# A change to a kernel

A Trainium2 kernel in raw Bass. Each change is traced through the code before it is run; then its result is given, and at the end why.

## The inputs

From the reference program:

~~~python
kernel_name = 'mk_prb_d1_jaxref_r8_e1c067'
~~~

The reference program's inputs, by name, type and shape:

~~~text
L0_attn_x: float32 [16, 256, 128]
L0_attn_Wq: float32 [128, 128]
L0_attn_bq: float32 [128]
L0_attn_Wk: float32 [128, 128]
L0_attn_bk: float32 [128]
L0_attn_Wv: float32 [128, 128]
L0_attn_bv: float32 [128]
L0_attn_gamma: float32 [128]
L0_attn_beta: float32 [128]
L0_ffn_rms_weight: float32 [128]
L0_ffn_gate_w: float32 [8, 128]
L0_ffn_w1: float32 [8, 448, 128]
L0_ffn_w2: float32 [8, 128, 448]
L0_ffn_w3: float32 [8, 448, 128]
~~~

## The kernel

This version passes the check below. Parts that the changes do not touch are left out, as marked.

~~~python
from contextlib import ExitStack
import concourse.bass as bass
from concourse import mybir
ALU = mybir.AluOpType
ACT = mybir.ActivationFunctionType
AXX = mybir.AxisListType.X
F32 = mybir.dt.float32
BF16 = mybir.dt.bfloat16
I32 = mybir.dt.int32
U32 = mybir.dt.uint32
P = 128
B, T, C = 16, 256, 128
NT = B * T // P
H, DH = 16, 8
NEG = -(2.0 ** 32)
SCALE = 1.0 / float(DH) ** 0.5
CH = 4
CT = NT // CH
HALF = NT // 2
PAIRS = [(0, 0), (1, 1), (2, 0), (0, 1), (1, 0), (0, 2)]
Q_RUNS = [(0, 0, 3), (3, 0, 2), (5, 0, 1)]
K_RUNS = 2
KROW = len(PAIRS) * DH
MROW = KROW + 1
ROWS = MROW + 2
HIGH12 = 0xFFFFF000
E_, I_ = 8, 448
IQ = I_ // 4
# ... lines 29 to 31 left out
SQRT_SEED = 532369198.0
class When:
    def __init__(self, turn, r, span):
        self.turn, self.r, self.span = turn, r, span
        self.par = r % 2
        whole = isinstance(turn, int) and turn == 0
        self.first = whole and r < 2
        self.first4 = whole and r < 4
        self.zero = whole and r == 0
    def number(self):
        return self.turn * self.span + self.r
    def all(self, per, k):
        return self.turn * (self.span * per) + (self.r * per + k)
    def before(self, per, k=None, n=1):
        return self.turn * (self.span * per) + ((self.r - n) * per + (per if k is None else k))
    def two_before(self, per, k):
        return self.before(per, k, 2)
    def own(self, per, back=0):
        return self.turn * (self.span // 2 * per) + ((self.r - back) // 2 + 1) * per
    def own4(self, per):
        return self.turn * per + per
def build(nc, x, wq, bq, wk, bk, wv, bv, gamma, beta, rms_w, gate_wt, w13, w2t, out, dbg):
    with ExitStack() as ctx:
        def sb(name, shape, dt=F32):
            return ctx.enter_context(nc.sbuf_tensor(name, shape, dt))
        def sem(name):
            return ctx.enter_context(nc.semaphore(name))
# ... lines 59 to 63 left out
        y_tok = nc.dram_tensor("y_tok", (2 * B * T + NM * ST, C), F32).ap()
        X = sb("X", [P, NT, C])
        XN = sb("XN", [P, NT, C])
        Z = sb("Z", [P, NT, C])
        XNT = sb("XNT", [C, NT * P])
        tmp = sb("tmp", [P, 2, 5, CT * C])
        quo, qhi, qlo, phh, plh = ([tmp[:, i, k, :].rearrange("p (t c) -> p t c", c=C) for i in range(2)]
                                   for k in range(5))
        flat = tmp[:].rearrange("p a k n -> p (a k n)")
        half = [flat[:, h * HALF * C:(h + 1) * HALF * C] for h in range(2)]
# ... lines 74 to 80 stand in the diff
        wq_s, wk_s, wv_s = sb("wq_s", [C, C]), sb("wk_s", [C, C]), sb("wv_s", [C, C])
        bq_s, bk_s, rmsw_s = sb("bq_s", [C, 1]), sb("bk_s", [C, 1]), sb("rmsw_s", [C, 1])
        gate_s, gatew = sb("gate_s", [C, 8]), sb("gatew", [C, 8])
        bv_s = sb("bv_s", [1, C])
        gam_b, bet_b = sb("gam_b", [P, C]), sb("bet_b", [P, C])
        ident, identb = sb("ident", [P, P]), sb("identb", [P, P], BF16)
        ones1 = sb("ones1", [1, P])
        zero, tick = sb("zero", [P, 1]), sb("tick", [P, 1])
        onesb = sb("onesb", [1, 2, T], BF16)
        mq = sb("mq", [P, 4, P], BF16)
        mk = sb("mk", [P, 4, P], BF16)
        mrow = sb("mrow", [NT, P], BF16)
# ... lines 93 to 95 left out
        part = [sb(f"part{i}", [P, 2, 3, T], BF16) for i in range(2)]
        QA2 = [sb(f"QA{i}", [P, H, T], BF16) for i in range(2)]
        KA2 = [sb(f"KA{i}", [P, H, T], BF16) for i in range(2)]
        QA, KA = ([pair[i // 2][64 * (i % 2):64 * (i % 2) + ROWS] for i in range(4)] for pair in (QA2, KA2))
        VA = [sb(f"VA{i}", [P, 2, H, 32]) for i in range(2)]
# ... lines 101 to 108 left out
        logit = sb("logit", [P, NT, 8])
# ... lines 110 to 119 left out
        tiles, ends, base = sb("tiles", [P, E_]), sb("ends", [P, E_]), sb("base", [P, E_])
# ... lines 121 to 133 left out
        lnr, lns = VA[0][:, 1].rearrange("p (s h) d -> p s (h d)", s=2)[:, :, 0:C], [sb(f"lns{i}", [P, 2]) for i in range(5)]
        E0 = ctx.enter_context(nc.psum_tensor("E0", [P, 4, T], F32))
        E1 = ctx.enter_context(nc.psum_tensor("E1", [P, 4, P], F32))
        MX = [ctx.enter_context(nc.psum_tensor(f"MX{i}", [P, 512], F32)) for i in range(2)]
        PV = ctx.enter_context(nc.psum_tensor("PV", [P, 2, T], F32))
        TR = ctx.enter_context(nc.psum_tensor("TR", [P, H, 32], F32))
        MI = ctx.enter_context(nc.psum_tensor("MI", [P, 512], F32))
        x_in = [sem(f"x_in{c}") for c in range(2)]
        w_in, c_in = sem("w_in"), sem("c_in")
# ... lines 143 to 155 stand in the diff
        a_mt, a_qk, a_p0, a_p1, a_ot = sem("a_mt"), sem("a_qk"), sem("a_p0"), sem("a_p1"), sem("a_ot")
        v_V, v_max, v_O, v_oc = (sem("v_V"), sem("v_max"), sem("v_O"), sem("v_oc"))
        parts_made, m_made = sem("parts_made"), sem("m_made")
        g_rest, v_rest, g_xx = sem("g_rest"), sem("v_rest"), sem("g_xx")
        out_done = sem("out_done")
        zeroed, z_out = sem("zeroed"), sem("z_out")
        v_rrms, g_hn = sem("v_rrms"), sem("g_hn")
        v_rk, v_ln, y_in = sem("v_rk"), sem("v_ln"), [sem(f"y_in{c}") for c in range(4)]
        v_sel, t_rank, v_dlt, a_ex = sem("v_sel"), sem("t_rank"), sem("v_dlt"), sem("a_ex")
        v_slot = sem("v_slot")
        scat = sem("scat")
        slots_in = [sem(f"slots_in{i}") for i in range(4)]
        w_slot = [sem(f"w_slot{i}") for i in range(2)]
        w2_slot = [sem(f"w2_slot{i}") for i in range(2)]
        t_hT, v_hT, t_A, t_G, a_sg, v_uT = sem("t_hT"), sem("v_hT"), sem("t_A"), sem("t_G"), sem("a_sg"), sem("v_uT")
        t_o, a_o, t_eo, v_eo = sem("t_o"), sem("a_o"), sem("t_eo"), sem("v_eo")
        eo_out = [sem(f"eo_out{i}") for i in range(2)]
        g_tick, g_pad = sem("g_tick"), sem("g_pad")
# ... lines 174 to 176 left out
        N_AUG = 16 * (len(Q_RUNS) + K_RUNS + 1)
        def steps(eng, do):
            for t in range(-4, 3):
                do(lambda off: When((t + off) // 4, (t + off) % 4, 4), lambda off: 0 <= t + off < B, t)
            with eng.Fori(0, 2) as j:
                for s in range(3, 7):
                    do(lambda off: When(j + (s + off) // 4, (s + off) % 4, 4), lambda off: True, None)
            for t in range(11, 17):
                do(lambda off: When((t + off) // 4, (t + off) % 4, 4), lambda off: 0 <= t + off < B, t)
        FIRST_OF_DVE = 3
        def tile_steps(eng, do):
            for j in range(-2, 2):
                do(lambda off: When((j + off) // 4, (j + off) % 4, 4), lambda off: 0 <= j + off < NM, None)
# ... lines 190 to 196 stand in the diff
        def _(sp):
            for h in range(2):
                sl = slice(h * HALF, (h + 1) * HALF)
                sp.dma_start(X[:, sl, :], x_v[:, sl, :]).then_inc(x_in[h], 16)
            for dst, src in ((wq_s, wq), (wk_s, wk), (wv_s, wv), (gate_s, gate_wt)):
                sp.dma_start(dst[:], src).then_inc(w_in, 16)
            for dst, src in ((bq_s, bq), (bk_s, bk), (rmsw_s, rms_w)):
                sp.dma_start(dst[:], src.rearrange("(p o) -> p o", o=1)).then_inc(w_in, 16)
            sp.dma_start(bv_s[:], bv.rearrange("(o c) -> o c", o=1)).then_inc(w_in, 16)
            sp.dma_start(gam_b[:], gamma.partition_broadcast(P)).then_inc(w_in, 16)
            sp.dma_start(bet_b[:], beta.partition_broadcast(P)).then_inc(w_in, 16)
            sp.wait_ge(consts, N_CONST)
            for i in range(4):
# ... lines 210 to 212 left out
                for r in range(2):
                    sp.dma_start(KA[i][MROW + r:MROW + r + 1, :, :], minus).then_inc(c_in, 16)
            scr_m = scr_mask.rearrange("t p -> (t p)").rearrange("(o n) -> o n", o=1)
            def do(at, has, t):
# ... lines 217 to 219 left out
                if t == -3:
                    sp.wait_ge(v_mrow, 1)
                    sp.dma_start(scr_mask, mrow[:]).then_inc(mask_out, 16)
                    sp.wait_ge(mask_out, 16)
                if has(2):
# ... lines 225 to 227 left out
                    sp.dma_start(xnt[w.par][:], XNT[:, bass.ds(w.number() * T, T)]).then_inc(xnt_in[w.par], 16)
                if has(3):
                    w = at(3)
                    if not w.first4:
# ... lines 232 to 248 stand in the diff
                    for r in range(2):
                        sp.dma_start(QA[w.r][MROW + r:MROW + r + 1, :, :],
                                     mpart[:, r, :]).then_inc(m_in[w.par], 16)
                if has(4):
                    w = at(4)
                    sp.wait_ge(parts_made, w.all(1, 1))
                    sp.dma_start(scr[w.r].rearrange("s c u t -> u (s c) t"),
                                 part[w.par][:].rearrange("u s c t -> u (s c) t")).then_inc(part_out[w.par], 16)
# ... lines 257 to 259 left out
            def tile(at, has, settled):
                if has(2):
                    w = at(2)
                    expert = sp.value_load(tex[0:1, bass.ds(w.number(), 1)], min_val=0, max_val=E_ - 1)
                    if not w.first4:
                        sp.wait_ge(eo_out[w.par], w.own(32, back=4))
# ... lines 266 to 290 left out
        def _(pool):
# ... lines 292 to 313 left out
            nc.gpsimd.memset(VA[0][:, :, :, DH:DH + 1], 1.0).then_inc(consts, 1)
            nc.gpsimd.memset(VA[1][:, :, :, DH:DH + 1], 1.0).then_inc(consts, 1)
            nc.gpsimd.affine_select(out=ident[:], in_=ident[:], compare_op=ALU.is_equal, fill=0.0, base=0,
                                    pattern=[[-1, P]], channel_multiplier=1).then_inc(consts, 1)
            nc.gpsimd.affine_select(out=mq[:], in_=mq[:], compare_op=ALU.is_ge, fill=NEG, base=0,
                                    pattern=[[0, 4], [-1, P]], channel_multiplier=1).then_inc(consts, 1)
            nc.gpsimd.affine_select(out=mk[:], in_=mk[:], compare_op=ALU.is_ge, fill=NEG, base=0,
                                    pattern=[[0, 4], [1, P]], channel_multiplier=-1).then_inc(consts, 1)
            nc.gpsimd.affine_select(out=tri[:], in_=tri[:], compare_op=ALU.is_gt, fill=0.0, base=0,
# ... lines 323 to 331 stand in the diff
                    nc.gpsimd.tensor_tensor(o[c % 2], qlo[c % 2], st[n][:, sl].unsqueeze(2).broadcast_to([P, CT, C]),
                                            ALU.mult).then_inc(g_prod, 1)
            def do(at, has, t):
                if t is None or t >= FIRST_OF_DVE:
                    return
                if has(1):
                    w = at(1)
                    pool.wait_ge(a_mt, w.all(2, 2))
                    nc.gpsimd.tensor_tensor(mpart[:, 1, :], mfull[:], mpart[:, 0, :], ALU.subtract).then_inc(m_made, 1)
                w = at(4)
                pool.wait_ge(a_qk, w.all(4, 4))
                if not w.zero:
                    pool.wait_ge(parts_made, w.before(1))
                f, pt = qkf[w.par], part[w.par]
                nc.gpsimd.tensor_tensor(rest[:], f[:], pt[:, :, 0, :], ALU.subtract).then_inc(g_rest, 1)
                pool.wait_ge(g_rest, w.all(2, 1))
                nc.gpsimd.tensor_tensor(pt[:, :, 1, :], rest[:], zero[:].unsqueeze(2).broadcast_to([P, 2, T]),
                                        ALU.add).then_inc(g_rest, 1)
# ... lines 350 to 359 left out
            nc.gpsimd.tensor_tensor(HN[:, :, 0:C], XN[:], st["rrms"][:].unsqueeze(2).broadcast_to([P, NT, C]),
                                    ALU.mult).then_inc(g_hn, 1)
            pool.wait_ge(v_slot, 1)
            for i, wt in enumerate((wt1, wt2)):
# ... lines 364 to 367 left out
                nc.gpsimd.tensor_tensor(HN[:, :, C + 1:C + 2], wt[:].unsqueeze(2),
                                        zero[:].unsqueeze(2).broadcast_to([P, NT, 1]), ALU.add).then_inc(g_hn, 1)
                pool.wait_ge(g_hn, 3 + 2 * i)
                for t in range(NT):
                    nc.gpsimd.indirect_dma_start(
                        out=slots, out_offset=bass.IndirectOffsetOnAxis(ap=slot[i][:, t:t + 1], axis=0),
                        in_=HN[:, t, :], in_offset=None).then_inc(scat, 16)
            nc.gpsimd.tensor_tensor(X[:], X[:], XN[:], ALU.add).then_inc(g_xx, 1)
            def tile(at, has, settled):
                if has(-1):
                    w = at(-1)
                    pool.wait_ge(v_eo, w.all(1, 1))
                    nc.gpsimd.tensor_tensor(tick[:], zero[:], zero[:], ALU.add).then_inc(g_tick, 1)
                    for s in range(2):
                        nc.gpsimd.indirect_dma_start(
                            out=y_tok, out_offset=bass.IndirectOffsetOnAxis(
# ... lines 384 to 389 stand in the diff
                for q in range(2 * c, 2 * c + 2):
# ... lines 391 to 416 stand in the diff
                    if not (w.zero and g < 2):
                        act.wait_ge(t_PV, w.all(4, g - 1))
                    nc.scalar.activation(p0[g % 2][:], E0[:], ACT.Exp, scale=SCALE).then_inc(a_p0, 1)
                    act.wait_ge(t_E1, n)
                    nc.scalar.activation(p1[g % 2][:], E1[:], ACT.Exp, scale=SCALE).then_inc(a_p1, 1)
                def out_t(w, g):
# ... lines 423 to 425 left out
                    nc.scalar.copy(ot[w.par][:, g, :], PV[:, 0, :]).then_inc(a_ot, 1)
                if has(0):
                    exps(at(0), 0)
                if has(1):
                    w = at(1)
                    act.wait_ge(t_MT, w.all(1, 1))
                    if not w.zero:
                        act.wait_ge(m_made, w.before(1))
# ... lines 434 to 461 left out
            def tile(at, has, settled):
# ... lines 463 to 469 left out
                if has(0):
# ... lines 471 to 474 left out
                    nc.scalar.copy(oT[w.par], PV[:, 0, :]).then_inc(a_o, 1)
            tile_steps(act, tile)
        @block.vector
        def _(dve):
            seq = [0]
            def link(ins):
                seq[0] += 1
# ... lines 482 to 497 stand in the diff
                    link(nc.vector.reciprocal(u, y))
                    link(STT(v, a, 0.5, u, ALU.mult, ALU.mult))
                    link(STT(y, y, 0.5, v, ALU.mult, ALU.add))
            def root_exact(a, y):
                yh, yl, r, u, v = (st[n][:] for n in ("yh", "yl", "r", "u", "v"))
                link(TS(yh.bitcast(U32), y.bitcast(U32), HIGH12, None, ALU.bitwise_and))
                link(TT(yl, y, yh, ALU.subtract))
                link(TT(r, yh, yh, ALU.mult))
                link(TT(r, a, r, ALU.subtract))
                link(TT(v, yh, yl, ALU.mult))
                link(STT(r, v, -2.0, r, ALU.mult, ALU.add))
                link(TT(v, yl, yl, ALU.mult))
                link(TT(r, r, v, ALU.subtract))
                link(nc.vector.reciprocal(u, y))
                link(STT(r, r, 0.5, u, ALU.mult, ALU.mult))
                link(TT(y, y, r, ALU.add))
# ... lines 514 to 546 stand in the diff
                for i, p in enumerate((phh, qhi, plh, qlo)):
                    if i < 2:
                        dve.wait_ge(a_prod, (2 * c + 1 + i) * CT)
                    else:
                        dve.wait_ge(g_prod, 2 * c + i - 1)
# ... lines 552 to 568 stand in the diff
                                          half[h].rearrange("p (t c) -> p t c", c=C), AXX))
# ... lines 570 to 579 stand in the diff
                    dve.wait_ge(t_MT, w.two_before(1, 1))
                bank = MX[u % 2][:]
                if u < 4:
                    o, i = mx[w.par][:, 0, 4 * u:4 * u + 4], bank.rearrange("p (h k) -> p h k", h=4)
                else:
                    o, i = mx[w.par][:, 1, 2 * u - 8:2 * u - 6], bank.rearrange("p (h k) -> p h k", h=2)
                nc.vector.reduce_max(o, i, AXX).then_inc(v_max, 1)
            def attended(w, blk):
                dve.wait_ge(t_TR, w.all(2, blk + 1))
                tile = w.number() * 2 + blk
                k = blk * 4
                if blk == 0 and not w.zero:
                    dve.wait_ge(v_oc, w.before(8))
                TS(den[:], TR[:, :, DH], 1e-30, None, ALU.max).then_inc(v_oc, 1)
                dve.wait_ge(v_oc, w.all(8, k + 1))
                nc.vector.reciprocal(rden[:], den[:]).then_inc(v_oc, 1)
                dve.wait_ge(v_oc, w.all(8, k + 2))
                TS(den[:], rden[:], st["mask"][:, bass.ds(tile, 1)], None, ALU.mult).then_inc(v_oc, 1)
                dve.wait_ge(v_oc, w.all(8, k + 3))
                z = Z[:, bass.ds(tile, 1), :].rearrange("p o c -> p (o c)")
                TT(z.rearrange("p (h d) -> p h d", h=H), TR[:, :, 0:DH],
                   den[:].unsqueeze(2).broadcast_to([P, H, DH]), ALU.mult).then_inc(v_O, 1)
                dve.wait_ge(v_O, w.all(2, blk + 1))
# ... lines 603 to 608 stand in the diff
                for i in range(2):
                    link(nc.vector.reduce_max(top[i][:], lg, AXX))
                    link(TT(ohs[:], lg, wide_e(top[i][:]), ALU.is_equal))
                    link(TT(ohs[:], ohs[:], rank8[:].unsqueeze(1).broadcast_to([P, NT, E_]), ALU.mult))
                    link(nc.vector.reduce_max(first[:], ohs[:], AXX))
                    link(TT(oh[i][:], ohs[:], wide_e(first[:]), ALU.is_equal))
                    if i == 0:
                        link(STT(lg2[:], oh[0][:], -1e30, lg, ALU.mult, ALU.add))
                        lg = lg2[:]
                TT(sel[:], oh[0][:], oh[1][:], ALU.add).then_inc(v_sel, 1)
                TT(dlt[:], top[1][:], top[0][:], ALU.subtract).then_inc(v_dlt, 1)
            def rank():
                dve.wait_ge(v_rk, 1)
# ... lines 622 to 647 left out
            def do(at, has, t):
# ... lines 649 to 657 left out
                for u in range(12):
# ... lines 659 to 662 left out
                    if u == 5 and t == 1:
                        dve.wait_ge(v_logit, 1)
                        dve.wait_ge(t_rank, 1)
                        nc.vector.tensor_copy(rk[:].rearrange("p k t e -> p (k t e)"), MI[:]).then_inc(v_rk, 1)
                    if u == 5 and has(1) and (t is None or t >= FIRST_OF_DVE):
                        w = at(1)
                        dve.wait_ge(a_mt, w.all(2, 2))
                        dve.wait_ge(m_made, w.before(1))
                        TT(mpart[:, 1, :], mfull[:], mpart[:, 0, :], ALU.subtract).then_inc(m_made, 1)
                if has(4) and (t is None or t >= FIRST_OF_DVE):
                    w = at(4)
                    dve.wait_ge(a_qk, w.all(4, 4))
                    dve.wait_ge(parts_made, w.before(1))
                    f, pt = qkf[w.par], part[w.par]
                    n = 2 * (FIRST_OF_DVE + 4)
                    TT(rest[:], f[:], pt[:, :, 0, :], ALU.subtract).then_inc(v_rest, 1)
                    dve.wait_ge(v_rest, w.all(2, 1 - n))
                    TT(pt[:, :, 1, :], rest[:], zero[:].unsqueeze(2).broadcast_to([P, 2, T]),
# ... lines 681 to 686 stand in the diff
                    rank()
                if t == 2:
# ... lines 689 to 696 stand in the diff
                    dve.wait_ge(v_ln, w.all(N_LN, k[0]))
                tiles = bass.ds(w.number() * 2, 2)
                z = Z[:, tiles, :]
# ... lines 700 to 718 stand in the diff
                dve.wait_ge(a_sg, w.all(2, h + 1))
                dve.wait_ge(t_G, w.all(2, h + 1))
                if not w.first:
                    dve.wait_ge(t_o, w.two_before(1, 1))
                TT(uT[w.par][:, 2 * h:2 * h + 2, :], sg[h], MOE_G[h][0:IQ], ALU.mult).then_inc(v_uT, 1)
            def tile(at, has, settled):
                if has(1):
                    gated(at(1), 0)
                if has(-1):
                    w = at(-1)
                    dve.wait_ge(t_eo, w.all(1, 1))
                    if not w.first:
                        dve.wait_ge(eo_out[w.par], w.own(32, back=2))
                    if not w.zero:
# ... lines 733 to 738 stand in the diff
                    w = at(2)
                    dve.wait_ge(t_hT, w.all(1, 1))
# ... lines 741 to 748 stand in the diff
                dve.wait_ge(y_in[c], 32)
                link(TT(X[:, s, :], X[:, s, :], y1[:, s, :], ALU.add))
                TT(X[:, s, :], X[:, s, :], y2[:, s, :], ALU.add).then_inc(out_done, 1)
        @block.tensor
        def _(pe):
            mm = nc.tensor.matmul
# ... lines 755 to 762 stand in the diff
                        pe.wait_ge(a_turn, q - 1)
                    bank = E0[:, 2 * (q % 2):2 * (q % 2) + 2, :].rearrange("p a (b t) -> p (a b) t", t=P)
# ... lines 765 to 779 stand in the diff
                    pe.wait_ge(v_max, w.all(12, u - 1))
                blk = u // 4 > 0
                n = 2 if blk else 4
                width = 256 if blk else 128
                q0 = 128 if blk else 0
                for i in range(n):
                    h = (2 * (u - 4) if blk else 4 * u) + i
                    mm(bank[:, i * width:(i + 1) * width], q[0:KROW + 1, h, q0:q0 + P], k[0:KROW + 1, h, 0:width],
                       start=(i == 0), stop=False, skip_group_check=True)
                diag = bank[:].rearrange("p (h k) -> p h k", h=n)[:, :, width - P:width]
                mm(diag, identb[:], mq[:, 0:n, :], start=False, stop=True, skip_group_check=True).then_inc(t_MX, 1)
            def exp_scores(w, g):
                q, k = QA[w.r], KA[w.r]
                if g == 0:
                    pe.wait_ge(m_in[w.par], w.own(32))
                if not (w.zero and g == 0):
                    pe.wait_ge(a_p0, w.all(4, g))
                for half in range(2):
# ... lines 798 to 800 left out
                    last = mm(E0[:, 2 * half:2 * half + 2, 0:P], identb[:], mk[:, 0:2, :],
# ... lines 802 to 811 left out
            def weigh(w, g):
# ... lines 813 to 822 left out
                for i in range(4):
                    last = mm(o[32 * i:32 * i + 32, P:T], va[:, 1, 4 * g + i, :], p1[g % 2][:, i, :],
                              start=False, stop=True, skip_group_check=True)
                last.then_inc(t_PV, 1)
            def turn(w, blk):
# ... lines 828 to 831 left out
                for g in range(4):
                    last = nc.tensor.transpose(TR[:, 4 * g:4 * g + 4, :], ot[w.par][:, g, blk * P:(blk + 1) * P], ident[:])
                last.then_inc(t_TR, 1)
            def do(at, has, t):
                def maxima(*units):
# ... lines 837 to 845 stand in the diff
                    w = at(1)
                    if has(3):
                        pe.wait_ge(a_qk, w.all(4, 12))
                    elif has(2):
                        pe.wait_ge(a_qk, w.all(4, 8))
                    else:
                        pe.wait_ge(a_qk, w.all(4, 4))
                    pe.wait_ge(xnt_in[w.par], w.own(16))
                    for s in range(2):
                        mm(MI[:, s * C:(s + 1) * C], xnt[w.par][:, s * P:(s + 1) * P], wv_s[:],
                           start=(s == 0), stop=False, skip_group_check=True)
                        last = mm(MI[:, s * C:(s + 1) * C], ones1[:], bv_s[:], start=False, stop=True,
                                  skip_group_check=True)
                    last.then_inc(t_VB, 1)
                maxima(0, 1)
                if has(1):
# ... lines 862 to 864 left out
                    for blk in range(2):
                        last = nc.tensor.transpose(MI[0:H, blk * P:(blk + 1) * P], mx[w.par][:, blk, :], ident[:])
# ... lines 867 to 874 left out
                if t == 1:
                    pe.wait_ge(v_sel, 1)
                    pe.wait_ge(a_mt, at(1).all(2, 2))
                    s2 = sel[:].rearrange("p t e -> p (t e)")
                    mm(MI[:, 0:T], tri[:], s2, start=True, stop=False, skip_group_check=True)
                    mm(MI[:, T:2 * T], onesm[:], s2, start=False, stop=True, skip_group_check=True).then_inc(t_rank, 1)
                maxima(5)
                if has(0):
                    exp_scores(at(0), 2)
                    weigh(at(0), 1)
# ... lines 885 to 902 stand in the diff
                    weigh(at(0), 2)
                maxima(9, 10)
                if has(0):
# ... lines 906 to 913 left out
            pe.wait_ge(a_mt, 2 * B)
            def hidden(w, h):
# ... lines 916 to 918 left out
                for q in range(2):
                    last = mm(MOE_E0[h][0:IQ, q, :], wt[:, 0, 2 * h + q, :], hT[w.par],
# ... lines 921 to 924 left out
                for q in range(2):
                    last = mm(MOE_G[h][0:IQ, q, :], wt[:, 1, 2 * h + q, :], hT[w.par],
                              start=(q == 0), stop=True, skip_group_check=True)
                last.then_inc(t_G, 1)
            def tile(at, has, settled):
# ... lines 930 to 934 left out
                if has(-1):
# ... lines 936 to 939 left out
                    for s in range(2):
                        last = nc.tensor.transpose(TR[:, 4 * s:4 * s + 4, :], oT[w.par][:, s * P:(s + 1) * P], ident[:])
# ... lines 942 to 944 left out
                if has(2):
# ... lines 946 to 949 left out
                    for s in range(2):
                        last = nc.tensor.transpose(MI[:, s * P:(s + 1) * P], hs[w.r][:, s, 0:C], ident[:])
                    last.then_inc(t_hT, 1)
                if has(0):
# ... lines 954 to 958 left out
                    for q in range(4):
                        last = mm(PV[:, 0, :], w2s[w.par][:, q, :], uT[w.par][:, q, :],
# ... lines 961 to 969 left out
    E, I, D = n["w1"].shape
# ... lines 971 to 989 left out
~~~

## The check

Each version is built for the chip and then run in the instruction-level simulator with its race detector on. The run must end, and the outputs must be finite and agree with the reference within bounds. A version can fail by a data race, a semaphore race, a deadlock, NaN or inf, wrong values, a read of memory that it has not written, or a refusal by the build. The simulator fills memory that was never written with NaN and refuses most reads of bytes that still belong to an earlier tile.

## Change 1, to the kernel above

~~~diff
--- before.py
+++ after.py
@@ -74,7 +74,7 @@
         HN = flat[:, 0:NT * ROW].rearrange("p (t c) -> p t c", c=ROW)
         pad = flat[:, 0:NM * ST // P * ROW].rearrange("p (n c) -> p n c", c=ROW)
         y1, y2 = (flat[:, k * NT * C:(k + 1) * NT * C].rearrange("p (t c) -> p t c", c=C) for k in range(2))
-        lanes = sb("lanes", [P, HALF, 16])
+        lanes = flat[:, 2 * HALF * C:2 * HALF * C + NT * 16].rearrange("p (t l) -> p t l", l=16)
         anew = Z[:].rearrange("p t c -> p (t c)")[:, 0:HALF * C]
         st = {n: sb("st_" + n, [P, NT]) for n in
               ("mean", "a", "y", "u", "v", "yh", "yl", "r", "sdh", "sdl", "rs", "mask", "neg", "rrms")}
@@ -143,13 +143,14 @@
         consts = sem("consts")
         v_chain = sem("v_chain")
         v_xn, v_gw, v_neg = sem("v_xn"), sem("v_gw"), sem("v_neg")
+        v_cen, g_sq, v_rs, a_quo, g_lo = sem("v_cen"), sem("g_sq"), sem("v_rs"), sem("a_quo"), sem("g_lo")
         v_split, a_prod, g_prod = sem("v_split"), sem("a_prod"), sem("g_prod")
         t_turn, a_turn, t_logit, v_logit, a_sq = (sem("t_turn"), sem("a_turn"), sem("t_logit"), sem("v_logit"),
                                                   sem("a_sq"))
         t_neg, v_mrow, mask_out = sem("t_neg"), sem("v_mrow"), sem("mask_out")
         xnt_in = [sem(f"xnt_in{i}") for i in range(2)]
         part_out = [sem(f"part_out{i}") for i in range(2)]
-        aug_in = [sem(f"aug_in{i}") for i in range(2)]
+        aug_in = [sem(f"aug_in{i}") for i in range(4)]
         m_in = [sem(f"m_in{i}") for i in range(2)]
         t_PJ, t_VB, t_MT = sem("t_PJ"), sem("t_VB"), sem("t_MT")
         t_E0, t_E1, t_MX, t_PV, t_TR = sem("t_E0"), sem("t_E1"), sem("t_MX"), sem("t_PV"), sem("t_TR")
@@ -190,7 +191,7 @@
             with eng.Fori(0, B // 2) as i:
                 for s in range(2, 6):
                     do(lambda off: When(i + (s + off) // 4, (s + off) % 4, 4), lambda off: True,
-                       When(i, (s - 2) // 2, 2) if s % 2 == 0 else None)
+                       (When(i, (s - 2) // 2, 2), s % 2))
             for j in range(2 * B + 2, NM + 1):
                 do(lambda off: When((j + off) // 4, (j + off) % 4, 4), lambda off: 0 <= j + off < NM, None)
         @block.sync
@@ -232,17 +233,17 @@
                         sp.wait_ge(t_E1, w.before(4, 4, n=4))
                     mine = scr_m[:, bass.ds(w.number() * T, T)]
                     sp.dma_start(KA[w.r][KROW:KROW + 1, :, :],
-                                 mine.unsqueeze(1).broadcast_to([1, H, T])).then_inc(aug_in[w.par], 16)
+                                 mine.unsqueeze(1).broadcast_to([1, H, T])).then_inc(aug_in[w.r], 16)
                     sp.wait_ge(part_out[w.par], w.own(16))
                     part_rows = [scr[w.r, side].rearrange("c (d h) t -> (c d) h t", d=DH) for side in range(2)]
                     for n, c, k in Q_RUNS:
                         sp.dma_start(QA[w.r][n * DH:(n + k) * DH],
-                                     part_rows[0][c * DH:(c + k) * DH]).then_inc(aug_in[w.par], 16)
+                                     part_rows[0][c * DH:(c + k) * DH]).then_inc(aug_in[w.r], 16)
                     kq = scr[w.r, 1].rearrange("c (d h) t -> c d (h t)", d=DH)
                     sp.dma_start(KA[w.r][0:4 * DH],
                                  part_rows[1][0:2 * DH].unsqueeze(0).broadcast_to([2, 2 * DH, H, T])
-                                 .rearrange("r c h t -> r c (h t)")).then_inc(aug_in[w.par], 16)
-                    sp.dma_start(KA[w.r][4 * DH:6 * DH], kq[0:3:2]).then_inc(aug_in[w.par], 16)
+                                 .rearrange("r c h t -> r c (h t)")).then_inc(aug_in[w.r], 16)
+                    sp.dma_start(KA[w.r][4 * DH:6 * DH], kq[0:3:2]).then_inc(aug_in[w.r], 16)
                 if has(1):
                     w = at(1)
                     sp.wait_ge(m_made, w.all(1, 1))
@@ -323,9 +324,14 @@
                                     pattern=[[1, P]], channel_multiplier=-1).then_inc(consts, 1)
             pool.wait_ge(consts, N_CONST + 6)
             nc.gpsimd.tensor_copy(identb[:], ident[:]).then_inc(consts, 1)
+            pool.wait_ge(v_cen, 1)
+            nc.gpsimd.tensor_tensor(half[0].rearrange("p (t c) -> p t c", c=C), XN[:, 0:HALF, :], XN[:, 0:HALF, :],
+                                    ALU.mult).then_inc(g_sq, 1)
             for c in range(CH):
                 sl = slice(c * CT, (c + 1) * CT)
                 pool.wait_ge(v_split, c + 1)
+                nc.gpsimd.tensor_tensor(qlo[c % 2], quo[c % 2], qhi[c % 2], ALU.subtract).then_inc(g_lo, 1)
+                pool.wait_ge(g_lo, c + 1)
                 for k, (o, n) in enumerate(((plh, "sdh"), (qlo, "sdl"))):
                     if k:
                         pool.wait_ge(g_prod, 2 * c + 1)
@@ -384,6 +390,7 @@
                                 ap=hs[w.r][:, s, C:C + 1].bitcast(I32), axis=0),
                             in_=eo[w.par][:, s, :], in_offset=None).then_inc(eo_out[w.par], 16)
             tile_steps(pool, tile)
+        TRM = TR[0:NT, 0:4, :].rearrange("p a b -> p (a b)")
         @block.scalar
         def _(act):
             def turned(c):
@@ -391,26 +398,47 @@
                     act.wait_ge(t_turn, q + 1)
                     nc.scalar.copy(XNT[:, q * 4 * P:(q + 1) * 4 * P],
                                    E0[:, 2 * (q % 2):2 * (q % 2) + 2, :]).then_inc(a_turn, 1)
-            for c in range(CH):
-                act.wait_ge(v_split, c + 1)
+            def quotient(c):
+                if c == 0:
+                    act.wait_ge(v_rs, 1)
+                if c >= 2:
+                    act.wait_ge(v_xn, c - 1)
+                for t in range(CT):
+                    n = c * CT + t
+                    nc.scalar.activation(quo[c % 2][:, t, :], XN[:, n, :], ACT.Copy,
+                                         scale=st["rs"][:, n:n + 1]).then_inc(a_quo, 1)
+            def products(c):
                 for k, (o, n) in enumerate(((phh, "sdh"), (qhi, "sdl"))):
                     if k:
                         act.wait_ge(a_prod, (2 * c + 1) * CT)
+                        act.wait_ge(g_lo, c + 1)
+                    else:
+                        act.wait_ge(v_split, c + 1)
                     for t in range(CT):
                         nc.scalar.activation(o[c % 2][:, t, :], qhi[c % 2][:, t, :], ACT.Copy,
                                              scale=st[n][:, c * CT + t:c * CT + t + 1]).then_inc(a_prod, 1)
-                if c:
-                    turned(c - 1)
-            turned(CH - 1)
-            act.wait_ge(t_neg, 1)
-            nc.scalar.copy(mrow[:], MI[0:NT, 0:P]).then_inc(v_mrow, 1)
-            for h in range(2):
-                if h == 0:
-                    act.wait_ge(v_xn, CH)
-                nc.scalar.activation(half[h], XN[:, h * HALF:(h + 1) * HALF, :].rearrange("p t c -> p (t c)"),
-                                     ACT.Square).then_inc(a_sq, 1)
-            act.wait_ge(w_in, 160)
             def do(at, has, t):
+                if t == -4:
+                    quotient(0)
+                    quotient(1)
+                    products(0)
+                    quotient(2)
+                    products(1)
+                    turned(0)
+                    quotient(3)
+                    products(2)
+                    turned(1)
+                    act.wait_ge(w_in, 160)
+                if t == -3:
+                    products(3)
+                    turned(2)
+                if t == -2:
+                    turned(3)
+                    for h in range(2):
+                        nc.scalar.activation(half[h], XN[:, h * HALF:(h + 1) * HALF, :].rearrange("p t c -> p (t c)"),
+                                             ACT.Square).then_inc(a_sq, 1)
+                    act.wait_ge(t_neg, 1)
+                    nc.scalar.copy(mrow[:], TRM).then_inc(v_mrow, 1)
                 def exps(w, g):
                     n = w.all(4, g + 1)
                     act.wait_ge(t_E0, n)
@@ -482,16 +510,17 @@
                 ins.then_inc(v_chain, 1)
                 dve.wait_ge(v_chain, seq[0])
             TT, TS, STT = nc.vector.tensor_tensor, nc.vector.tensor_scalar, nc.vector.scalar_tensor_tensor
-            def row_sum(src):
-                link(TT(lanes[:], src[:, :, 0:16], src[:, :, 16:32], ALU.add))
+            def row_sum(src, n):
+                ln = lanes[:, 0:n, :]
+                link(TT(ln, src[:, :, 0:16], src[:, :, 16:32], ALU.add))
                 for k in range(2, 8):
-                    link(TT(lanes[:], lanes[:], src[:, :, 16 * k:16 * k + 16], ALU.add))
-                l4 = lanes[:].rearrange("p t (a b l) -> p t a b l", a=2, b=2)
+                    link(TT(ln, ln, src[:, :, 16 * k:16 * k + 16], ALU.add))
+                l4 = ln.rearrange("p t (a b l) -> p t a b l", a=2, b=2)
                 for a in range(2):
                     link(TT(l4[:, :, a, 0, :], l4[:, :, a, 0, :], l4[:, :, a, 1, :], ALU.add))
                 link(TT(l4[:, :, 0, 0, :], l4[:, :, 0, 0, :], l4[:, :, 1, 0, :], ALU.add))
-                link(TT(lanes[:, :, 0:4:2], lanes[:, :, 0:4:2], lanes[:, :, 1:4:2], ALU.add))
-                link(TT(lanes[:, :, 0:1], lanes[:, :, 0:1], lanes[:, :, 2:3], ALU.add))
+                link(TT(ln[:, :, 0:4:2], ln[:, :, 0:4:2], ln[:, :, 1:4:2], ALU.add))
+                link(TT(ln[:, :, 0:1], ln[:, :, 0:1], ln[:, :, 2:3], ALU.add))
             def root(a, y, u, v, link):
                 link(TS(y.bitcast(I32), a.bitcast(I32), 0.5, SQRT_SEED, ALU.mult, ALU.add))
                 for _ in range(3):
@@ -514,33 +543,36 @@
             sv = {n: v[:] for n, v in st.items()}
             def wide(n, s):
                 return st[n][:, s].unsqueeze(2).broadcast_to([P, s.stop - s.start, C])
-            dve.wait_ge(w_in, 160)
-            TS(gatew[:], gate_s[:], rmsw_s[:, 0:1], None, ALU.mult).then_inc(v_gw, 1)
+            for h in range(2):
+                s = slice(h * HALF, (h + 1) * HALF)
+                cen = XN[:, s, :]
+                dve.wait_ge(x_in[h], 16)
+                row_sum(X[:, s, :], HALF)
+                link(TS(st["mean"][:, s], lanes[:, 0:HALF, 0], 1.0 / C, None, ALU.mult))
+                TT(cen, X[:, s, :], wide("mean", s), ALU.subtract).then_inc(v_cen, 1)
+            dve.wait_ge(v_cen, 2)
+            link(TT(half[1].rearrange("p (t c) -> p t c", c=C), cen, cen, ALU.mult))
             dve.wait_ge(zeroed, 2)
             for h in range(2):
-                s = slice(h * HALF, (h + 1) * HALF)
-                cen, sq = XN[:, s, :], half[h]
-                dve.wait_ge(x_in[h], 16)
-                row_sum(X[:, s, :])
-                link(TS(st["mean"][:, s], lanes[:, :, 0], 1.0 / C, None, ALU.mult))
-                link(TT(cen, X[:, s, :], wide("mean", s), ALU.subtract))
-                link(TT(half[h].rearrange("p (t c) -> p t c", c=C), cen, cen, ALU.mult))
-                link(nc.vector.tensor_tensor_scan(sq, anew, sq, 0.0, ALU.mult, ALU.add))
-                sw = half[h].rearrange("p (t w i) -> p t w i", w=4, i=32)[:, :, :, 31]
-                link(TT(st["a"][:, s], sw[:, :, 0], sw[:, :, 1], ALU.add))
-                for i in range(2, 4):
-                    link(TT(st["a"][:, s], st["a"][:, s], sw[:, :, i], ALU.add))
+                if h == 0:
+                    dve.wait_ge(g_sq, 1)
+                link(nc.vector.tensor_tensor_scan(half[h], anew, half[h], 0.0, ALU.mult, ALU.add))
+            sw = flat[:, 0:NT * C].rearrange("p (t w i) -> p t w i", w=4, i=32)[:, :, :, 31]
+            link(TT(sv["a"], sw[:, :, 0], sw[:, :, 1], ALU.add))
+            for i in range(2, 4):
+                link(TT(sv["a"], sv["a"], sw[:, :, i], ALU.add))
             link(TS(sv["a"], sv["a"], 1.0 / C, 1e-5, ALU.mult, ALU.add))
             root(sv["a"], sv["y"], sv["u"], sv["v"], link)
             root_exact(sv["a"], sv["y"])
-            link(nc.vector.reciprocal(sv["rs"], sv["y"]))
+            nc.vector.reciprocal(sv["rs"], sv["y"]).then_inc(v_rs, 1)
             link(TS(sv["sdh"].bitcast(U32), sv["y"].bitcast(U32), HIGH12, None, ALU.bitwise_and))
             link(TT(sv["sdl"], sv["y"], sv["sdh"], ALU.subtract))
             def split(c):
-                s, k = slice(c * CT, (c + 1) * CT), c % 2
-                link(TT(quo[k], XN[:, s, :], wide("rs", s), ALU.mult))
-                link(TS(qhi[k].bitcast(U32), quo[k].bitcast(U32), HIGH12, None, ALU.bitwise_and))
-                TT(qlo[k], quo[k], qhi[k], ALU.subtract).then_inc(v_split, 1)
+                k = c % 2
+                dve.wait_ge(a_quo, (c + 1) * CT)
+                if c >= 2:
+                    dve.wait_ge(v_xn, c - 1)
+                TS(qhi[k].bitcast(U32), quo[k].bitcast(U32), HIGH12, None, ALU.bitwise_and).then_inc(v_split, 1)
             def remainder(c):
                 s, k = slice(c * CT, (c + 1) * CT), c % 2
                 cen = XN[:, s, :]
@@ -552,17 +584,18 @@
                     link(TT(cen, cen, p[k], ALU.subtract))
                 link(TT(cen, cen, wide("rs", s), ALU.mult))
                 TT(cen, quo[k], cen, ALU.add).then_inc(v_xn, 1)
-                dve.wait_ge(v_xn, c + 1)
             split(0)
+            split(1)
             for c in range(CH):
-                if c + 1 < CH:
-                    split(c + 1)
                 remainder(c)
-            for h in range(2):
-                s = slice(h * HALF, (h + 1) * HALF)
-                row_sum(XN[:, s, :])
-                link(TS(st["mask"][:, s], lanes[:, :, 0], 0.0, None, ALU.not_equal))
+                if c + 2 < CH:
+                    split(c + 2)
+            dve.wait_ge(v_xn, CH)
+            row_sum(XN[:], NT)
+            link(TS(sv["mask"], lanes[:, :, 0], 0.0, None, ALU.not_equal))
             TS(sv["neg"], sv["mask"], 1.0, -NEG, ALU.subtract, ALU.mult).then_inc(v_neg, 1)
+            dve.wait_ge(w_in, 160)
+            TS(gatew[:], gate_s[:], rmsw_s[:, 0:1], None, ALU.mult).then_inc(v_gw, 1)
             for h in range(2):
                 dve.wait_ge(a_sq, h + 1)
                 link(nc.vector.reduce_sum(st["rrms"][:, h * HALF:(h + 1) * HALF],
@@ -570,10 +603,6 @@
             link(TS(sv["a"], sv["rrms"], 1.0 / C, 1e-6, ALU.mult, ALU.add))
             root(sv["a"], sv["y"], sv["u"], sv["v"], link)
             nc.vector.reciprocal(sv["rrms"], sv["y"]).then_inc(v_rrms, 1)
-            dve.wait_ge(v_rrms, 1)
-            dve.wait_ge(t_logit, 1)
-            TT(logit[:], E1[:, 0:2, :].rearrange("p a (t e) -> p (a t) e", e=E_),
-               st["rrms"][:].unsqueeze(2).broadcast_to([P, NT, E_]), ALU.mult).then_inc(v_logit, 1)
             def reduce(w, u):
                 dve.wait_ge(t_MX, w.all(12, u + 1))
                 if u == 0 and not w.first:
@@ -603,6 +632,11 @@
                 TT(z, z, XN[:, bass.ds(tile, 1), :].rearrange("p o c -> p (o c)"), ALU.add).then_inc(v_oc, 1)
             def wide_e(v):
                 return v.unsqueeze(2).broadcast_to([P, NT, E_])
+            def logits():
+                dve.wait_ge(v_rrms, 1)
+                dve.wait_ge(t_logit, 1)
+                TT(logit[:], E1[:, 0:2, :].rearrange("p a (t e) -> p (a t) e", e=E_),
+                   st["rrms"][:].unsqueeze(2).broadcast_to([P, NT, E_]), ALU.mult).then_inc(v_logit, 1)
             def choose():
                 dve.wait_ge(v_logit, 1)
                 lg = logit[:]
@@ -681,6 +715,8 @@
                        ALU.add).then_inc(v_rest, 1)
                     dve.wait_ge(v_rest, w.all(2, 2 - n))
                     TT(pt[:, :, 2, :], rest[:], pt[:, :, 1, :], ALU.subtract).then_inc(parts_made, 1)
+                if t == -1:
+                    logits()
                 if t == 0:
                     choose()
                 if t == 1:
@@ -689,8 +725,8 @@
                     place()
             steps(dve, do)
             N_LN = 21
-            def settle(w):
-                k = [0]
+            def settle(w, part):
+                k = [(0, 3, 10, 17)[part]]
                 def link(ins):
                     k[0] += 1
                     ins.then_inc(v_ln, 1)
@@ -700,19 +736,29 @@
                 mu, a, y, u, v = (x[:] for x in lns)
                 def wide(n):
                     return n.unsqueeze(2).broadcast_to([P, 2, C])
-                link(nc.vector.reduce_sum(mu, z, AXX))
-                link(TS(mu, mu, 1.0 / C, None, ALU.mult))
-                link(TT(z, z, wide(mu), ALU.subtract))
-                link(TT(lnr, z, z, ALU.mult))
-                link(nc.vector.reduce_sum(a, lnr, AXX))
-                link(TS(a, a, 1.0 / C, 1e-8, ALU.mult, ALU.add))
-                root(a, y, u, v, link)
-                link(nc.vector.reciprocal(u, y))
-                link(TT(z, z, wide(u), ALU.mult))
-                link(TT(z, z, gam_b[:].unsqueeze(1).broadcast_to([P, 2, C]), ALU.mult))
-                link(TT(z, z, bet_b[:].unsqueeze(1).broadcast_to([P, 2, C]), ALU.add))
-                link(TT(X[:, tiles, :], X[:, tiles, :], z, ALU.add))
-                assert k[0] == N_LN
+                def newton():
+                    link(nc.vector.reciprocal(u, y))
+                    link(STT(v, a, 0.5, u, ALU.mult, ALU.mult))
+                    link(STT(y, y, 0.5, v, ALU.mult, ALU.add))
+                if part == 0:
+                    link(nc.vector.reduce_sum(mu, z, AXX))
+                    link(TS(mu, mu, 1.0 / C, None, ALU.mult))
+                    link(TT(z, z, wide(mu), ALU.subtract))
+                if part == 1:
+                    link(TT(lnr, z, z, ALU.mult))
+                    link(nc.vector.reduce_sum(a, lnr, AXX))
+                    link(TS(a, a, 1.0 / C, 1e-8, ALU.mult, ALU.add))
+                    link(TS(y.bitcast(I32), a.bitcast(I32), 0.5, SQRT_SEED, ALU.mult, ALU.add))
+                    newton()
+                if part == 2:
+                    newton()
+                    newton()
+                    link(nc.vector.reciprocal(u, y))
+                if part == 3:
+                    link(TT(z, z, wide(u), ALU.mult))
+                    link(TT(z, z, gam_b[:].unsqueeze(1).broadcast_to([P, 2, C]), ALU.mult))
+                    link(TT(z, z, bet_b[:].unsqueeze(1).broadcast_to([P, 2, C]), ALU.add))
+                    link(TT(X[:, tiles, :], X[:, tiles, :], z, ALU.add))
             dve.wait_ge(g_xx, 1)
             dve.wait_ge(v_oc, 8 * B)
             def gated(w, h):
@@ -733,6 +779,8 @@
                         dve.wait_ge(g_tick, w.before(1))
                     TT(eo[w.par], TR[:, 0:8, :].rearrange("p (s a) b -> p s (a b)", s=2),
                        hs[w.r][:, :, C + 1:C + 2].broadcast_to([P, 2, C]), ALU.mult).then_inc(v_eo, 1)
+                if settled:
+                    settle(settled[0], 2 * settled[1])
                 if has(1):
                     gated(at(1), 1)
                 if has(2):
@@ -741,8 +789,8 @@
                     if not w.first:
                         dve.wait_ge(t_G, w.two_before(2, 2))
                     TS(hT[w.par], MI[:, 0:ST], rmsw_s[:, 0:1], None, ALU.mult).then_inc(v_hT, 1)
-                if settled is not None:
-                    settle(settled)
+                if settled:
+                    settle(settled[0], 2 * settled[1] + 1)
             tile_steps(dve, tile)
             for c in range(4):
                 s = slice(c * NT // 4, (c + 1) * NT // 4)
@@ -755,8 +803,7 @@
             pe.wait_ge(consts, N_CONST + 7)
             pe.wait_ge(w_in, 160)
             pe.wait_ge(c_in, 16 * 12)
-            pe.wait_ge(v_gw, 1)
-            for c in range(CH):
+            def turn_xn(c):
                 pe.wait_ge(v_xn, c + 1)
                 for q in range(2 * c, 2 * c + 2):
                     if q >= 2:
@@ -765,15 +812,13 @@
                     for i in range(4):
                         last = nc.tensor.transpose(bank[:, i, :], XN[:, 4 * q + i, :], ident[:])
                     last.then_inc(t_turn, 1)
-            pe.wait_ge(v_neg, 1)
-            nc.tensor.transpose(MI[0:NT, 0:P], st["neg"][:], ident[:]).then_inc(t_neg, 1)
-            pe.wait_ge(a_turn, 2 * CH)
-            lgs = E1[:, 0:2, :].rearrange("p a (t e) -> p (a t) e", e=E_)
-            for t in range(NT):
-                last = mm(lgs[:, t, :], XNT[:, t * P:(t + 1) * P], gatew[:], start=(t == 0), stop=True,
-                          skip_group_check=True)
-            last.then_inc(t_logit, 1)
-            pe.wait_ge(v_mrow, 1)
+            def route():
+                pe.wait_ge(v_gw, 1)
+                lgs = E1[:, 0:2, :].rearrange("p a (t e) -> p (a t) e", e=E_)
+                for t in range(NT):
+                    last = mm(lgs[:, t, :], XNT[:, t * P:(t + 1) * P], gatew[:], start=(t == 0), stop=True,
+                              skip_group_check=True)
+                last.then_inc(t_logit, 1)
             def max_unit(w, u):
                 q, k, bank = QA[w.r], KA[w.r], MX[u % 2]
                 if not (w.zero and u < 2):
@@ -837,9 +882,40 @@
                     if has(2):
                         w = at(2)
                         if 0 in units:
-                            pe.wait_ge(aug_in[w.par], w.own(N_AUG))
+                            pe.wait_ge(aug_in[w.r], w.own4(N_AUG))
                         for u in units:
                             max_unit(w, u)
+                def project():
+                    if not has(4):
+                        return
+                    w = at(4)
+                    if has(1):
+                        pe.wait_ge(a_mt, at(1).all(2, 2))
+                    elif has(3):
+                        pe.wait_ge(a_qk, w.before(4))
+                    if t == 1:
+                        pe.wait_ge(v_rk, 1)
+                    tok = XNT[:, bass.ds(w.number() * T, T)]
+                    mm(MI[:, 0:T], wq_s[:], tok, start=True, stop=False, skip_group_check=True)
+                    mm(MI[:, T:2 * T], wk_s[:], tok, start=False, stop=True,
+                       skip_group_check=True).then_inc(t_PJ, 1)
+                if t == -4:
+                    turn_xn(0)
+                    turn_xn(1)
+                    pe.wait_ge(a_turn, 2)
+                    project()
+                if t == -3:
+                    turn_xn(2)
+                    project()
+                if t == -2:
+                    turn_xn(3)
+                    pe.wait_ge(a_turn, 4)
+                    project()
+                    pe.wait_ge(v_neg, 1)
+                    nc.tensor.transpose(TRM, st["neg"][:], ident[:]).then_inc(t_neg, 1)
+                if t == -1:
+                    pe.wait_ge(a_turn, 2 * CH)
+                    route()
                 if has(0):
                     exp_scores(at(0), 0)
                 if has(1):
@@ -885,18 +961,8 @@
                 maxima(6, 7)
                 if has(-1):
                     turn(at(-1), 1)
-                if has(4):
-                    w = at(4)
-                    if has(1):
-                        pe.wait_ge(a_mt, at(1).all(2, 2))
-                    elif has(3):
-                        pe.wait_ge(a_qk, w.before(4))
-                    if t == 1:
-                        pe.wait_ge(v_rk, 1)
-                    tok = XNT[:, bass.ds(w.number() * T, T)]
-                    mm(MI[:, 0:T], wq_s[:], tok, start=True, stop=False, skip_group_check=True)
-                    mm(MI[:, T:2 * T], wk_s[:], tok, start=False, stop=True,
-                       skip_group_check=True).then_inc(t_PJ, 1)
+                if t is None or t >= -1:
+                    project()
                 maxima(8)
                 if has(0):
                     exp_scores(at(0), 3)
~~~

### Trace

1. The diff, in order.
- `lanes`: own buffer becomes `flat[:, 4096:4608]`, [P, 32, 16].
- New semaphores `v_cen, g_sq, v_rs, a_quo, g_lo`; `aug_in` goes from 2 to 4, indexed by `w.r`.
- `settled` becomes a tuple on every Fori step.
- Pool: squares half 0 and computes `qlo`.
- `TRM`: view of TR for the mask transpose.
- Act: `quotient`, `products`, `turned`, squares and `mrow` move into t = -4..-2.
- DVE: `row_sum(src, n)`, new statistics order, new `split` and `remainder`; `logits()` moves to t = -1.
- `settle` in four parts.
- PE: `turn_xn` and `route` move into the steps, and `project` moves earlier within the steps t = -4 to -2.

2. Does `lanes` meet live bytes? `flat` holds 2·5·1024 = 10240 columns. `half[0]` is 0:2048 and `half[1]` is 2048:4096. Set 0 is quo 0, qhi 1024, qlo 2048, phh 3072, plh 4096; set 1 starts at 5120. So of these chunk buffers `lanes` overlaps only `plh[0]`. During the means Pool writes only 0:2048. `plh[0]` is first written after `v_split` 1, past the last linked mean read. `row_sum(XN[:], NT)` follows `dve.wait_ge(v_xn, CH)`, past the remainder reads of `plh[0]`. Closed.

3. Statistics. Pool waits `v_cen` 1 before reading XN half 0. DVE waits `v_cen` 2 and squares `cen`, by then half 1. The scan of half 0 waits `g_sq` 1, and the half 1 square is linked. `sw` spans 4096 columns, [P, 32, 4]. `quotient(0)` waits `v_rs` 1, after those reads, so overwriting columns 0:1024 is ordered.

4. Chunk pipeline, CT = 8. `split(0)` needs `a_quo` 8, `split(1)` needs 16. `products(0)` waits `v_split` 1; its in-place `qhi` write waits `g_lo` 1, after Pool reads `qhi`. For c = 2, quotient and split both wait `v_xn` 1, so set 0 is free; c = 3 waits 2. Act then passes `turned(0)`, fed by `turn_xn(0)`, which needs only `v_xn` 1. `split(3)` needs `a_quo` 32, from `quotient(3)` after `turned(0)`. `remainder(2)` needs `products(2)`, issued after `v_split` 3. No cycle. Removing the wait at the end of `remainder` leaves the next chunk on disjoint XN slices, and the DVE reads of `rs` are ordered through `v_rs` and `a_quo`.

5. Turning. Transpose q waits `a_turn` q-1. At t = -3, q = 4 and 5 need 3 and 4, given by `turned(1)` at t = -4. At t = -2, q = 6 and 7 need 5 and 6, given by `turned(2)`. Projections of batches 0 to 3 read tiles 0-1, 2-3, 4-5, 6-7, that is q = 0, 0, 1, 1; `a_turn` has reached 2, 4, 6, 8. Batch 1 waits `a_qk` 4, batch 2 waits 8. Squares follow `turned(3)`, hence `v_xn` 4.

6. Does sync's wait on `v_mrow` at t = -3 close a cycle? Act makes `mrow` at t = -2, before its batch 2 projection work. PE reaches that transpose after `a_qk` 8. Sync sent part 0 at t = -4; part 1 being held back matters only to batch 3. No cycle. XNT reads by sync follow `v_mrow`, issued after all `turned` copies. TRM is 32 by 128 in TR's bank; its next write is at t = 1, behind many Act increments after the copy.

7. `aug_in`: one mask, three Q and two K increments make 96 per batch; `own4(96)` gives 96, 192 and so on per `w.r`. It matches.

8. `settle`: parts end at 3, 10, 17 and 21. Seven for part 1 is three plus the seed plus three; seven for part 2 is two `newton` calls plus a reciprocal. `N_LN` is 21, and steps s = 2,3 then 4,5 supply the parts in order. `None` stays falsy.

9. The moved logits. `route()` at t = -1 writes `E1[:, 0:2, :]`, and DVE reads it:
`TT(logit[:], E1[:, 0:2, :]...).then_inc(v_logit, 1)`.
In DVE's `do` this stands after all twelve reductions of batch 1 at t = -1. Which PE instruction next writes E1? `exp_scores(at(0), 0)`, first at t = 0. Is that write behind the DVE read?

10. For batch 0, g = 0 the printed waits are `m_in[w.par]` 32, with the `a_p0` wait skipped. `m_in` comes from `m_made` 1, made by Pool from `a_mt` 2, made by Act from `t_MT`, which rests on batch 0's maxima. Those are DVE's t = -2 work, before the logits read. PE's latest wait on DVE in t = -1 is `v_max` for batch 1 unit 11, `w.all(12, 10)` = 22, also before it. `v_V` of batch 0 belongs to the same step's `has(1)` work, and its lines are not printed. No printed wait reaches `v_logit`.

11. Was this closed before? Yes: the logits read stood in DVE's prologue, so PE's first `v_max` wait at t = -2 implied it. The move drops that implication. The same-step `v_max` waits at t = 0, `w.all(12, -1)` = 23 and then 24, come after the first exp group and still only imply batch 1's reductions.

12. Lines 802 to 811, the E1 part of `exp_scores`, are left out. A wait on `v_logit` there would close the pair; the diff adds none, and the old kernel did not need one. The pair is PE writing and DVE reading the same columns of one PSUM bank. The Trainium skill's PSUM page states that the hardware neither arbitrates nor stalls there, and wants a semaphore guard per bank and quadrant.

13. Other consumers of the move: `choose()` at t = 0 waits `v_logit`, and `rrms` is waited for inside `logits()`. Both hold.

14. Weighing. Buffers, counts and wait cycles close. The open place is E1 between the t = -1 logits read and the first exp group at t = 0. Nothing printed orders the pair, so the forecast is a data race, with doubt left by the unprinted E1 lines.

Verdict before the run: it fails with a data race (chance of passing: 37 in 100).

### Result

The version passed the check.

## Why change 1 passed

A near version failed with a semaphore race:

~~~text
SemaphoreRace: SP (I-102) increments semaphore 129:aug_in0 from 96 to 112 and is not ordered after PE (I-3807)'s wait for it >= 96, which can be met by SP (I-84) (incremented it to 32), SP (I-85) (incremented it to 48), SP (I-86) (incremented it to 64), SP (I-87) (incremented it to 80), SP (I-88) (incremented it to 96) and also by SP (I-85) (incremented it to 48), SP (I-86) (incremented it to 64), SP (I-87) (incremented it to 80), SP (I-88) (incremented it to 96) and this update: on hardware the wait may pass after either.
~~~

From that version to this one:

~~~diff
--- before.py
+++ after.py
@@ -151,5 +151,5 @@
         xnt_in = [sem(f"xnt_in{i}") for i in range(2)]
         part_out = [sem(f"part_out{i}") for i in range(2)]
-        aug_in = [sem(f"aug_in{i}") for i in range(2)]
+        aug_in = [sem(f"aug_in{i}") for i in range(4)]
         m_in = [sem(f"m_in{i}") for i in range(2)]
         t_PJ, t_VB, t_MT = sem("t_PJ"), sem("t_VB"), sem("t_MT")
@@ -234,15 +234,15 @@
                     mine = scr_m[:, bass.ds(w.number() * T, T)]
                     sp.dma_start(KA[w.r][KROW:KROW + 1, :, :],
-                                 mine.unsqueeze(1).broadcast_to([1, H, T])).then_inc(aug_in[w.par], 16)
+                                 mine.unsqueeze(1).broadcast_to([1, H, T])).then_inc(aug_in[w.r], 16)
                     sp.wait_ge(part_out[w.par], w.own(16))
                     part_rows = [scr[w.r, side].rearrange("c (d h) t -> (c d) h t", d=DH) for side in range(2)]
                     for n, c, k in Q_RUNS:
                         sp.dma_start(QA[w.r][n * DH:(n + k) * DH],
-                                     part_rows[0][c * DH:(c + k) * DH]).then_inc(aug_in[w.par], 16)
+                                     part_rows[0][c * DH:(c + k) * DH]).then_inc(aug_in[w.r], 16)
                     kq = scr[w.r, 1].rearrange("c (d h) t -> c d (h t)", d=DH)
                     sp.dma_start(KA[w.r][0:4 * DH],
                                  part_rows[1][0:2 * DH].unsqueeze(0).broadcast_to([2, 2 * DH, H, T])
-                                 .rearrange("r c h t -> r c (h t)")).then_inc(aug_in[w.par], 16)
-                    sp.dma_start(KA[w.r][4 * DH:6 * DH], kq[0:3:2]).then_inc(aug_in[w.par], 16)
+                                 .rearrange("r c h t -> r c (h t)")).then_inc(aug_in[w.r], 16)
+                    sp.dma_start(KA[w.r][4 * DH:6 * DH], kq[0:3:2]).then_inc(aug_in[w.r], 16)
                 if has(1):
                     w = at(1)
@@ -883,5 +883,5 @@
                         w = at(2)
                         if 0 in units:
-                            pe.wait_ge(aug_in[w.par], w.own(N_AUG))
+                            pe.wait_ge(aug_in[w.r], w.own4(N_AUG))
                         for u in units:
                             max_unit(w, u)
~~~

The risk is the hoisted `project()`. SP may fill batch 2 only after `parts_made` 3, which depends on batch 2's projection. That projection used to follow `maxima(0, 1)` at t = -2, so it also followed PE's `aug_in` wait for batch 0. At t = -2 `project()` now comes before that wait, and the order is lost.

With two semaphores, batches 0 and 2 share `aug_in0`. The message shows it: SP (I-102) raises it from 96 to 112, ordered neither after PE (I-3807)'s wait for 96 nor after all the increments of batch 0 that the wait counts, so an increment of the later fill could stand in for one of batch 0's. I-102 is likely batch 2's mask-row DMA. The message states the rule. The DMA page gives the same hazard: two DMAs in flight on one semaphore can satisfy a wait early.

Indexing by `w.r` gives batch 2 its own semaphore. `aug_in[0]` is next raised for batch 4, at t = 1, behind `sp.wait_ge(t_E1, w.before(4, 4, n=4))`, which is 16 - 12 = 4. PE reaches `t_E1` 4 only in batch 0's exp groups at t = 0, after its wait at t = -2. `own4(N_AUG)` asks for 96, then 192, matching six DMAs of 16 per fill. The simulator pass does not show chip behaviour; a chip is not run.

The trace in hindsight. Step 7 went wrong by omission. It recounted 96 per batch and closed with "It matches", assuming that a right count makes a sound wait. It never asked what orders a later fill's increments after PE's wait or after the increments that the wait counts. The printed move of `project()` ahead of `maxima(0, 1)` at t = -2, set beside SP's `sp.wait_ge(parts_made, w.all(1, 1))`, shows why two semaphores fail. `sp.wait_ge(t_E1, w.before(4, 4, n=4))` shows why four hold.

Steps 12 and 14 turned "nothing printed orders the pair" into a forecast of a data race. The run found no race on E1 between the `logit` read and the first exp group. The printed lines do not show which wait orders them, so that point should have stayed open instead of deciding the verdict.

Step 6 is also loose: holding back part 1 delays batch 1's own `QA` and `KA` loads as well as batch 3. The conclusion of no cycle stands.

To carry over. When a producer is hoisted above a wait on its queue, list each DMA semaphore reused by parity and find what orders the next fill's first increment after the previous fill's wait or after the increments which that wait counts, besides checking the counts.
